# A change to a kernel

A Trainium2 kernel in raw Bass. Each change is traced through the code before it is run; then its result is given, and at the end why.

## The inputs

From the reference program:

~~~python
kernel_name = 'mk_conv_seq_d1_conv_nchw512_1da565'
_drawn_inputs = setup_inputs
def setup_inputs(seed: int = 0):
    np.random.seed(seed)
    _w = jnp.asarray
    def _rec_inputs():
        import jax
        import jax.numpy as jnp
        _gk = jax.random.key(seed)
        x = 7.22e-05 + 1 * jax.random.normal(jax.random.fold_in(_gk, 1), (16, 512, 32, 32), jnp.float32)
        return x
    x = _rec_inputs()
    def _L0_conv_setup():
        import jax, jax.numpy as jnp
        import numpy as np
        NUM_HEADS = 8
        NUM_GROUPS = 32
        EPS = 1e-05
        def group_norm(x, w, b):
            B, C, H, W = x.shape
            xg = x.reshape(B, NUM_GROUPS, -1)
            mean = xg.mean(axis=-1, keepdims=True)
            var = xg.var(axis=-1, keepdims=True)
            xg = (xg - mean) * jax.lax.rsqrt(var + EPS)
            return xg.reshape(B, C, H, W) * w[None, :, None, None] + b[None, :, None, None]
        key = jax.random.key(seed)
        ks = jax.random.split(key, 3)
        B, C, H, W = (16, 512, 32, 32)
        x = jax.random.normal(ks[0], (B, C, H, W), dtype=jnp.float32)
        norm_w = jnp.ones((C,), jnp.float32)
        norm_b = jnp.zeros((C,), jnp.float32)
        qkv_w = jax.random.normal(ks[1], (3 * C, C), dtype=jnp.float32) * C ** (-0.5)
        qkv_b = jnp.zeros((3 * C,), jnp.float32)
        proj_w = jax.random.normal(ks[2], (C, C), dtype=jnp.float32) * C ** (-0.5)
        proj_b = jnp.zeros((C,), jnp.float32)
        return {'x': x, 'norm_w': norm_w, 'norm_b': norm_b, 'qkv_w': qkv_w, 'qkv_b': qkv_b, 'proj_w': proj_w, 'proj_b': proj_b}
    _L0_conv_all = _L0_conv_setup()
    _L0_conv_in = {k: v for k, v in _L0_conv_all.items() if k in ('norm_w', 'norm_b', 'qkv_w', 'qkv_b', 'proj_w', 'proj_b', )}
    del _L0_conv_all
    return {
        "x": x,
        "L0_conv_norm_w": _L0_conv_in["norm_w"],
        "L0_conv_norm_b": _L0_conv_in["norm_b"],
        "L0_conv_qkv_w": _L0_conv_in["qkv_w"],
        "L0_conv_qkv_b": _L0_conv_in["qkv_b"],
        "L0_conv_proj_w": _L0_conv_in["proj_w"],
        "L0_conv_proj_b": _L0_conv_in["proj_b"],
    }
def setup_inputs(seed=0):
    import zlib
    import numpy as np
    out = dict(_drawn_inputs(seed))
    spreads = {'L0_conv_norm_w': (1.0, 0.2),
     'L0_conv_norm_b': (0.0, 0.1),
     'L0_conv_qkv_b': (0.0, 0.1),
     'L0_conv_proj_b': (0.0, 0.1)}
    factors = {}
    for name, (base, spread) in spreads.items():
        noise = np.random.default_rng([zlib.crc32(name.encode()), seed]).standard_normal(out[name].shape)
        drawn = base * np.exp(spread * noise) if base else spread * noise
        out[name] = jnp.asarray(drawn.astype(out[name].dtype))
    for name, factor in factors.items():
        out[name] = (out[name] * factor).astype(out[name].dtype)
    return out
~~~

## The kernel

This version passes the check below. Parts that the changes do not touch are left out, as marked.

~~~python
from contextlib import ExitStack
from dataclasses import dataclass
import numpy as np
import concourse.bass as bass
from concourse import mybir
ALU = mybir.AluOpType
ACT = mybir.ActivationFunctionType
AX_X = mybir.AxisListType.X
F32 = mybir.dt.float32
F16 = mybir.dt.float16
P = 128
GROUPS = 32
# ... lines 13 to 15 left out
STRIDE = 8
# ... lines 17 to 19 left out
class Step:
    loop: object
    k: int
    def __add__(self, n):
        return Step(self.loop, self.k + n)
    def __sub__(self, n):
        return Step(self.loop, self.k - n)
    def of_image(self):
        return Step(self.loop, self.k - self.k % 4)
    def at(self, a, b=0):
        return a * self.k + b if self.loop is None else self.loop * (STRIDE * a) + (a * self.k + b)
def build_attention_block(nc, x, norm_w, norm_b, qkv_w, qkv_b, proj_w, proj_b, ident_in, group_in, out):
    B, C, H, W = x.shape
    L = H * W
    HEADS = 8
    D = C // HEADS
    CT = C // P
    LT = L // P
    PAIRS = HEADS // 2
    T = B * PAIRS
    HALF = L // 2
    QT = HALF // P
    SLOTS = LT
    ROWS = 3 * C + C
    RT = ROWS // P
    AHEAD = CT + 2
    SCALE = float(D) ** -0.5
    assert D == 64 and HALF == 512 and CT == 4 and LT == 8 and PAIRS == CT and T % 2 == 0
    PERIODS = 4
    ROW = 32
    K0, K1, Q0, Q1, V0, V1, O0, O1 = range(8)
    FIRST = ((0, K0), (0, Q0), (0, K1), (0, Q1), (0, V0), (0, V1), (1, K0))
    RANK = {K0: 1, Q0: 2, K1: 3, Q1: 4}
    MAXES_AHEAD = 10
    x_tiles = x.rearrange("b (t p) h w -> (b t) p (h w)", p=P)
    out_tiles = out.rearrange("b (t p) h w -> (b t) p (h w)", p=P)
    value_rows = nc.dram_tensor("value_rows", [2, C], F32, kind="Internal").ap()
    neg_rows = nc.dram_tensor("neg_rows", [4, HALF], F32, kind="Internal").ap()
    inverse_sums = nc.dram_tensor("inverse_sums", [4, HALF], F32, kind="Internal").ap()
    with ExitStack() as ctx:
        def sb(name, shape, dt=F32):
            return ctx.enter_context(nc.sbuf_tensor(name, shape, dt))
        def sem(name):
            return ctx.enter_context(nc.semaphore(name))
# ... lines 64 to 67 left out
        h_hi = sb("h_hi", [P, 2 * CT, L], F16)
        h_lo = sb("h_lo", [P, 2 * CT, L], F16)
        o_hi = sb("o_hi", [P, 2 * PAIRS, L], F16)
        o_lo = sb("o_lo", [P, 2 * PAIRS, L], F16)
# ... lines 72 to 82 left out
        prob = [prob_all[:, i] for i in range(SLOTS)]
        key_sums_all = sb("key_sums_all", [P, 4, 2, HALF])
        key_sums = [[key_sums_all[:, 2 * par + i] for i in range(2)] for par in range(2)]
        z_rows = sb("z_rows", [P, HALF])
        z_cols = sb("z_cols", [P, 4, QT])
        z_inv = sb("z_inv", [P, 4, QT])
        denom = [sb(f"denom{i}", [P, HALF]) for i in range(2)]
        o_raw = [[sb(f"o_raw{par}{i}", [P, HALF]) for i in range(2)] for par in range(2)]
        ident = sb("ident", [P, P])
        group_mean = sb("group_mean", [P, P])
        ones = sb("ones", [P, 32])
# ... lines 94 to 101 left out
        bias = sb("bias", [P, RT])
        row_max = sb("row_max", [P, RT])
        row_scale = sb("row_scale", [P, RT])
# ... lines 105 to 110 left out
        g_mean = sb("g_mean", [P, AHEAD])
        dev = sb("dev", [P, AHEAD])
        dev2 = sb("dev2", [P, AHEAD])
        spread = sb("spread", [P, AHEAD])
        var_eps = sb("var_eps", [P, AHEAD])
        rstd = sb("rstd", [P, AHEAD])
# ... lines 117 to 128 stand in the diff
            return row_homes[t // 8][:, (t % 8) * C : (t % 8 + 4) * C].rearrange("p (t c) -> p t c", c=C)
        def x_home(m):
            home = (o_hi, o_lo)[m // CT][:, 2 * (m % CT) : 2 * (m % CT) + 2, :]
            return home.rearrange("p a l -> p (a l)").bitcast(F32)
        rows = key_sums_all[:, 0:2].rearrange("p i h l -> p (i h l)").rearrange("p (r c) -> p r c", r=4)
        NORM_W, NORM_B, V_BIAS, V_SCALE = range(4)
        tiles = [ctx.enter_context(nc.psum_tensor(f"tile{i}", [P, 2, HALF], F32)) for i in range(3)]
        pv = ctx.enter_context(nc.psum_tensor("pv", [P, HALF], F32))
        side = ctx.enter_context(nc.psum_tensor("side", [P, HALF], F32))
        turns = (side[:], pv[:])
# ... lines 139 to 162 left out
        s_qkhi = sem("s_qkhi")
        s_qklo = sem("s_qklo")
        s_vnew = sem("s_vnew")
# ... lines 166 to 168 left out
        s_out = sems("s_out")
# ... lines 170 to 172 left out
        s_pool = sem("s_pool")
        s_max = sem("s_max")
        s_maxed = sem("s_maxed")
# ... lines 176 to 178 left out
        s_sub = sem("s_sub")
        s_nbias = sem("s_nbias")
        s_z = sem("s_z")
        s_zrow = sem("s_zrow")
        s_zcols = sem("s_zcols")
        s_zinv = sem("s_zinv")
        s_zdram = sem("s_zdram")
        s_denom = sem("s_denom")
# ... lines 187 to 200 stand in the diff
                one(Step(None, k), before=k > 0, proj=k >= PAIRS)
            rounds = (T - AHEAD - PAIRS - 1) // STRIDE
# ... lines 203 to 211 stand in the diff
            ahead = t.loop is not None or k < T - 2
            proj = k >= PAIRS
            return [(t + 1, Q0) if qkv else None, (t + 1, V0) if qkv else None,
                    (t + 1, K1) if qkv else None, (t + 1, V1) if qkv else None,
                    (t + 1, Q1) if qkv else None, (t - PAIRS, O0) if proj else None,
                    (t + 2, K0) if ahead else None, (t - PAIRS, O1) if proj else None]
# ... lines 218 to 221 left out
        def side_before(t, b):
            groups = (side_groups(t - 1) if t.loop is not None or t.k > 0 else [(Step(None, 1), K0)]) + side_groups(t)[:b]
            return [g for g in groups if g][-1]
        def side_number(t, b):
            if t.loop is not None:
                return t.at(8, len(FIRST) - 2 * PAIRS + b)
# ... lines 228 to 237 stand in the diff
                sp.wait_ge(semaphore, value)
                sp.sem_inc(s_passed["sp"], 1)
            sp.dma_start(rows[:, NORM_W, :], norm_w.rearrange("(a c) -> a c", a=1).to_broadcast([P, C])).then_inc(s_setup_in, 16)
            sp.dma_start(rows[:, NORM_B, :], norm_b.rearrange("(a c) -> a c", a=1).to_broadcast([P, C])).then_inc(s_setup_in, 16)
            with nc.allow_non_contiguous_dma(reason="biases, once"):
                sp.dma_start(bias_in[:, 0 : RT - CT], qkv_b.rearrange("(t p) -> p t", p=P)).then_inc(s_setup_in, 16)
                sp.dma_start(bias_in[:, RT - CT : RT], proj_b.rearrange("(t p) -> p t", p=P)).then_inc(s_setup_in, 16)
            sp.dma_start(ident[:], ident_in).then_inc(s_setup_in, 16)
            sp.dma_start(group_mean[:], group_in).then_inc(s_setup_in, 16)
            for m in range(AHEAD):
                sp.dma_start(x_home(m), x_tiles[m, :, :]).then_inc(s_xn, 16)
            qkv_rows = qkv_w.rearrange("(t p) c -> p t c", p=P)
            for part in (2, 0, 1):
                sp.dma_start(w_rows(CT * part), qkv_rows[:, CT * part : CT * (part + 1), :]).then_inc(s_w_in[part], 16)
            sp.dma_start(w_rows(3 * CT), proj_w.rearrange("(t p) c -> p t c", p=P)).then_inc(s_w_in[3], 16)
            sp.wait_ge(s_vscale, 1)
            with nc.allow_non_contiguous_dma(reason="scales and biases, once"):
                sp.dma_start(value_rows[0, :].rearrange("(t p) -> p t", p=P), row_scale[:, 2 * CT : 3 * CT]).then_inc(s_vscale_out, 16)
                sp.dma_start(value_rows[1, :].rearrange("(t p) -> p t", p=P), bias[:, 2 * CT : 3 * CT]).then_inc(s_vscale_out, 16)
# ... lines 257 to 261 left out
            def spread_maxima(t, qh):
                wait_passed(s_mboth, t.at(2, qh + 1))
                rows_of = neg_rows[2 * qh : 2 * qh + 2, :]
                sp.dma_start(rows_of.rearrange("h (p j) -> p h j", j=QT), neg_both[qh][:]).then_inc(s_mdram[qh], 16)
                wait_passed(s_mdram[qh], t.at(16, 32))
                for h in range(2):
                    sp.dma_start(shift[qh][:, h, :], neg_rows[2 * qh + h : 2 * qh + h + 1, :].to_broadcast([P, HALF])).then_inc(s_shift[qh], 16)
            def sum_columns(t):
                wait_passed(s_zrow, t.at(1, 1))
                for row in range(4):
                    sp.dma_start(z_cols[:, row, :], z_rows[ROW * row : ROW * row + 1, :]).then_inc(s_zcols, 16)
            def denominators(t):
                wait_passed(s_zinv, t.at(1, 1))
                wait_passed(s_denom, t.at(64, 64))
                sp.dma_start(inverse_sums.rearrange("h (p j) -> p h j", j=QT), z_inv[:]).then_inc(s_zdram, 16)
                wait_passed(s_omul, t.at(2, 2))
                wait_passed(s_zdram, t.at(16, 32))
                for row in range(4):
                    qh, h = divmod(row, 2)
                    sp.dma_start(denom[qh][D * h : D * h + D, :], inverse_sums[row : row + 1, :].to_broadcast([D, HALF])).then_inc(s_denom, 16)
            def load_residual(o):
                wait_passed(s_y, o.at(2, 2))
                for qh in range(2):
                    sp.dma_start(x_res[qh][:], x_tiles[ds(o.at(1), 1), :, qh * HALF : (qh + 1) * HALF].rearrange("a p l -> p (a l)")).then_inc(s_res[qh], 16)
            def store(o, qh):
                wait_passed(s_y, o.at(2, 2 + qh + 1))
                sp.dma_start(out_tiles[ds(o.at(1), 1), :, qh * HALF : (qh + 1) * HALF].rearrange("a p l -> p (a l)"), y_tile[qh][:]).then_inc(s_out[qh], 16)
            spread_maxima(Step(None, 0), 0)
            def pair(t, par, before, qkv, ahead, norm, proj):
                if norm:
                    wait_passed(s_hlo, t.at(1, AHEAD))
# ... lines 293 to 297 left out
                if before:
                    denominators(t - 1)
                spread_maxima(t, 1)
                if proj:
                    load_residual(t - PAIRS)
                if qkv:
# ... lines 304 to 327 stand in the diff
        def _(pe):
            pe.wait_ge(s_setup_in, 16 * 6)
            def group_product(m, n=1):
                pe.wait_ge(s_stats, m.at(1, n))
                pe.matmul(tiles[2][:, 0, 0:n], group_mean[:], mean_var[:, 0:n, 0], start=True, stop=True).then_inc(s_gmean, n)
            def group_spread(m, n=1):
                pe.wait_ge(s_spread, m.at(1, n))
                pe.matmul(tiles[2][:, 0, 8 : 8 + n], group_mean[:], spread[:, 0:n], start=True, stop=True).then_inc(s_gvar, n)
            group_product(Step(None, 0), AHEAD)
            group_spread(Step(None, 0), AHEAD)
            pe.wait_ge(s_vareps, AHEAD)
            for t in range(RT):
                pe.wait_ge(s_wrow, t + 1)
                if t >= 2:
                    pe.wait_ge(s_wlo, t - 1)
                for c in range(CT):
# ... lines 344 to 352 stand in the diff
                    mm = pe.matmul(bank, w_lo[:, c, w0 : w0 + P], r_hi, start=False, stop=(c == CT - 1))
                return mm
            def value_products(of, slot, vh, bank):
                for lt in range(4 * vh, 4 * vh + 4):
                    dst = bank[:, (lt % 4) * P : (lt % 4 + 1) * P]
                    for c in range(CT):
# ... lines 359 to 362 left out
                        mm = pe.matmul(dst, hl, wh, start=False, stop=(c == CT - 1))
                return mm
            def side_read(target, group):
                if group in (V0, V1):
                    pe.wait_ge(s_vnew, target.at(2, group - V0 + 1))
                elif group in (O0, O1):
                    pe.wait_ge(s_yproj, target.at(2, group - O0 + 1))
                else:
                    pe.wait_ge(s_qklo, target.at(4, RANK[group]))
            def side_product(target, group, bank=side[:]):
                slot = CT * (target.k // CT % 2)
                of = target.k % CT
                if group in (V0, V1):
                    mm = value_products(of, slot, group - V0, bank)
                elif group in (O0, O1):
                    mm = projection_products(3 * C + P * of, o_hi, o_lo, slot, group - O0, bank)
                elif group in (K0, K1):
                    mm = projection_products(C + P * of, h_hi, h_lo, slot, group - K0, bank)
                else:
                    mm = projection_products(P * of, h_hi, h_lo, slot, group - Q0, bank)
                mm.then_inc(s_side_full, 1)
            def max_tile(par, qh, i, bank):
                j, kh = divmod(i, 2)
                for h in range(2):
                    r = slice(D * h, D * h + D)
                    mm = pe.matmul(bank[:, h, :], q_hi[par][r, qh * HALF + j : (qh + 1) * HALF : QT],
                                   k_hi[par][r, kh * HALF : (kh + 1) * HALF], start=True, stop=True)
                mm.then_inc(s_max, 1)
            def maximum(t, par, p, m, qkv):
# ... lines 392 to 409 left out
            def last_of_tile_2(t, p, qkv):
                if MAXES_AHEAD - LT + 4 * p + 2 < 8 or qkv:
                    pe.wait_ge(s_maxed, t.at(2 * LT, MAXES_AHEAD + 4 * p + 3))
                else:
                    pe.wait_ge(s_sub, t.at(2 * LT, 4 * p + 4))
            def scores(t, par, u, bank):
# ... lines 416 to 425 left out
                for h, r in enumerate(half_rows):
                    mm = pe.matmul(bank[:, h, :], k_lo[par][r, keys], q_hi[par][r, cols], start=False, stop=True)
                mm.then_inc(s_full, 1)
            def values(t, par, u):
                qh, kt = divmod(u, LT)
                if u == 0:
                    pe.wait_ge(s_vnew, t.at(2, 2))
                if kt == 0:
                    pe.wait_ge(s_oraw, t.at(2, qh + 1))
                pe.wait_ge(s_exp, t.at(2 * LT, u + 3))
                for h in range(2):
# ... lines 437 to 447 stand in the diff
                if use >= 2:
                    side_read(Step(None, FIRST[use - 2][0]), FIRST[use - 2][1])
                side_product(Step(None, target), group, turns[use % 2])
            pe.wait_ge(s_qkhi, 4)
            for n in range(MAXES_AHEAD):
                if n >= 3:
                    pe.wait_ge(s_maxed, n - 2)
                max_tile(0, n // 8, n % 8, tiles[n % 3])
            def side_of(t, k):
                if side_groups(t)[k]:
                    target, group = side_groups(t)[k]
                    if group in (Q0, K0):
                        pe.wait_ge(s_hlo, target.of_image().at(1, CT))
                    if group == O0:
                        pe.wait_ge(s_olo, t.of_image().at(2, 2))
                    side_read(*side_before(t, k))
                    side_product(target, group)
# ... lines 465 to 471 stand in the diff
                        pe.wait_ge(s_maxed, t.at(2 * LT, MAXES_AHEAD - 1))
                    else:
                        last_of_tile_2(t, p - 1, qkv)
                    if p == 1 and before:
                        pe.wait_ge(s_zrow, t.at(1))
                    if p == 2 and norm:
                        pe.wait_ge(s_spread, (t + AHEAD).at(1, 1))
# ... lines 479 to 484 stand in the diff
                    scores(t, par, u + 2, tiles[1])
                    maximum(t, par, p, 2, qkv)
                    for back in (4, 3, 2, 1):
                        if p > 0:
                            values(t, par, u - back)
                        elif before:
                            values(t - 1, 1 - par, 2 * LT - back)
                    maximum(t, par, p, 3, qkv)
                    pe.wait_ge(s_sub, t.at(2 * LT, u + 5))
# ... lines 494 to 500 stand in the diff
                    if p == 2 and norm:
# ... lines 502 to 575 stand in the diff
            act.sem_inc(s_oraw, 1)
            def normed_high(m, x_tile):
                act.wait_ge(s_xnorm, m.at(1, 1))
                act.sem_inc(s_passed["act"], 1)
                act.activation(h_hi[:, m.k % (2 * CT), :], x_tile, ACT.Copy).then_inc(s_hhi, 1)
            for m in range(AHEAD):
                normed_high(Step(None, m), x_home(m))
            for t in range(RT):
                act.wait_ge(s_wt, t + 1)
                act.activation(w_hi[:, :, t * P : (t + 1) * P], tiles[1 + t % 2][:, 0, :].rearrange("p (c r) -> p c r", c=CT),
                               ACT.Copy).then_inc(s_whi, 1)
            def side_out(use, target, group, bank=side[:]):
                par = target.k % 2
                act.wait_ge(s_side_full, use + 1)
                if group in (V0, V1):
                    vh = group - V0
                    act.activation(v[par][:, 4 * vh : 4 * vh + 4, :].rearrange("p t d -> p (t d)"), bank, ACT.Copy).then_inc(s_vnew, 1)
# ... lines 593 to 604 left out
            def projected(use, o, qh, bank=side[:]):
                r = 3 * CT + o.k % CT
                act.wait_ge(s_side_full, use + 1)
                act.wait_ge(s_out[qh], o.at(16, 16))
                act.activation(y_tile[qh][:], bank, ACT.Identity, bias=bias[:, r : r + 1], scale=row_scale[:, r : r + 1]).then_inc(s_yproj, 1)
            def exponentials(t, u):
                act.wait_ge(s_sub, t.at(2 * LT, u + 3))
                act.activation(prob[u % SLOTS], prob[u % SLOTS], ACT.Exp, bias=exp_bias[:, 0:1], scale=SCALE).then_inc(s_exp, 1)
            def spreads(m):
                act.wait_ge(s_gmean, m.at(1, 1))
                act.activation(neg_mean[:], tiles[2][:, 0, 0:1], ACT.Copy, scale=-1.0).then_inc(s_dve, 1)
                act.activation(dev[:, 0:1], tiles[2][:, 0, 0:1], ACT.Identity, bias=mean_var[:, 0, 0:1], scale=-1.0).then_inc(s_dve, 2)
                act.wait_ge(s_dve, m.at(3, 3))
                act.activation(spread[:, 0:1], dev[:, 0:1], ACT.Identity, bias=mean_var[:, 0, 1:2], scale=dev[:, 0:1]).then_inc(s_spread, 1)
            def variance(m):
                act.wait_ge(s_gvar, m.at(1, 1))
                act.activation(var_eps[:, 0:1], tiles[2][:, 0, 8:9], ACT.Identity, bias=eps[:, 0:1]).then_inc(s_vareps, 1)
            def normalise(m, x_tile):
                act.wait_ge(s_rstd, m.at(1, 1))
                act.activation(norm_bias[:], neg_mean[:], ACT.Copy, scale=rstd[:, 0:1]).then_inc(s_nbias, 1)
                act.wait_ge(s_nbias, m.at(1, 1 - AHEAD))
                act.activation(x_tile, x_tile, ACT.Identity, bias=norm_bias[:, 0:1], scale=rstd[:, 0:1]).then_inc(s_xnorm, 1)
            def output(t, qh):
                act.wait_ge(s_pv, t.at(2 * LT, SLOTS + LT * (qh + 1)))
# ... lines 629 to 638 stand in the diff
            for use, (target, group) in enumerate(FIRST):
                side_out(use, Step(None, target), group, turns[use % 2])
            def side_evacuated(t, k):
                if side_groups(t)[k]:
                    target, group = side_groups(t)[k]
                    if group >= O0:
                        projected(side_number(t, k), target, group - O0)
                    else:
                        side_out(side_number(t, k), target, group)
            def pair(t, par, before, qkv, ahead, norm, proj):
                for p in range(PERIODS):
                    if p == 2 and before:
                        output_high(t - 1, 0)
                        output_high(t - 1, 1)
                    exponentials(t, 4 * p)
                    side_evacuated(t, 2 * p)
                    exponentials(t, 4 * p + 1)
# ... lines 656 to 662 stand in the diff
                        output(t, 0)
                    if p == 2 and norm:
                        variance(t + AHEAD)
                    if p == 3 and norm:
                        normalise(t + AHEAD, x_norm[:])
# ... lines 668 to 695 stand in the diff
            def link(ins):
                chain[0] += 1
                ins.then_inc(s_setup_v, 1)
                dve.wait_ge(s_setup_v, chain[0])
            dve.sem_inc(s_y, 2)
            link(dve.memset(ones[:], 1.0))
# ... lines 702 to 706 left out
            dve.sem_inc(s_sub, 2)
            dve.wait_ge(s_setup_in, 16 * 6)
            def statistics(m, x_tiles_in):
                n = len(x_tiles_in)
                dve.wait_ge(s_xn, m.at(16, 16 * n))
                for i, x_tile in enumerate(x_tiles_in):
                    for half in range(2):
                        dve.bn_stats(stats[:, i, half, :], x_tile[:, half * HALF : (half + 1) * HALF]).then_inc(s_bn, 1)
# ... lines 715 to 790 left out
            def side_low(target, group, bank=side[:]):
                par = target.k % 2
# ... lines 793 to 802 left out
            def reduce_max(n, qh, i, bank):
                j, kh = divmod(i, 2)
                dve.wait_ge(s_max, n + 1)
                dve.tensor_reduce(neg_max[qh][:, :, j, kh], bank[:], AX_X, ALU.max, negate=True).then_inc(s_maxed, 1)
            def max_columns(t, qh):
                dve.wait_ge(s_maxed, t.at(16, 8 * qh + 8))
                dve.wait_ge(s_mdram[qh], t.at(16, 16))
                dve.tensor_reduce(neg_both[qh][:], neg_max[qh][:], AX_X, ALU.min).then_inc(s_mboth, 1)
            def shifted(t, u, bank):
                qh, kt = divmod(u, LT)
                if kt == 0:
                    dve.wait_ge(s_shift[qh], t.at(32, 32))
                dve.wait_ge(s_full, t.at(2 * LT, u + 1))
                dve.wait_ge(s_pv, t.at(2 * LT, u + 1))
                dve.wait_ge(s_pool, t.at(14, 7 * qh + max(kt, 1)))
                dve.tensor_tensor(prob[u % SLOTS], bank[:], shift[qh][:], ALU.add).then_inc(s_sub, 1)
            def inverses(t):
                dve.wait_ge(s_zcols, t.at(64, 128))
                dve.wait_ge(s_zdram, t.at(16, 16))
                dve.reciprocal(z_inv[:], z_cols[:]).then_inc(s_zinv, 1)
# ... lines 823 to 830 left out
            def maximum(t, p, m, qkv):
                step = MAXES_AHEAD - LT + 4 * p + m
                if step < 8 or qkv:
                    reduce_max(t.at(2 * LT, MAXES_AHEAD + 4 * p + m), 0 if 8 <= step < 16 else 1, step % 8, tiles[2 if m == 2 else 0])
                if step == 7:
                    max_columns(t, 1)
                if step == 15 and qkv:
                    max_columns(t + 1, 0)
# ... lines 839 to 849 stand in the diff
                    shifted(t, u + 2, tiles[1])
                    maximum(t, p, 2, qkv)
                    maximum(t, p, 3, qkv)
# ... lines 853 to 892 stand in the diff
            pool.sem_inc(s_pool, 7)
            pool.sem_inc(s_z, 2)
            pool.sem_inc(s_omul, 2)
            pool.sem_inc(s_zcols, 64)
            pool.sem_inc(s_zdram, 16)
            pool.sem_inc(s_denom, 64)
            pool.sem_inc(s_olo, 2)
            for i in range(2):
                pool.sem_inc(s_out[i], 16)
# ... lines 902 to 904 left out
            def normed_low(m, x_tile):
                pool.wait_ge(s_hhi, m.at(1, 1))
                hi, lo = (h[:, m.k % (2 * CT), :] for h in (h_hi, h_lo))
                pool.tensor_tensor(lo, x_tile, hi, ALU.subtract).then_inc(s_hlo, 1)
# ... lines 909 to 912 left out
            def add_keys(t, u):
                qh, kt = divmod(u, LT)
                if kt == 0:
                    return
                acc = key_sums[t.k % 2][qh]
                pool.wait_ge(s_exp, t.at(2 * LT, u + 3))
                if kt == 1:
                    pool.wait_ge(s_z, t.at(1, 1))
                    pool.tensor_tensor(acc, prob[u % SLOTS - 1], prob[u % SLOTS], ALU.add).then_inc(s_pool, 1)
                else:
                    pool.wait_ge(s_pool, t.at(14, 7 * qh + 7 + kt - 1))
                    pool.tensor_tensor(acc, acc, prob[u % SLOTS], ALU.add).then_inc(s_pool, 1)
            def add_residual(o, qh):
                pool.wait_ge(s_yproj, o.at(2, qh + 1))
                pool.wait_ge(s_res[qh], o.at(16, 16))
                pool.tensor_tensor(y_tile[qh][:], y_tile[qh][:], x_res[qh][:], ALU.add).then_inc(s_y, 1)
            def divide(t, qh):
                out = o_raw[t.k % 2][qh]
                pool.wait_ge(s_denom, t.at(64, 128))
                pool.wait_ge(s_oraw, t.at(2, qh + 2))
                pool.tensor_tensor(out[:], out[:], denom[qh][:], ALU.mult).then_inc(s_omul, 1)
            def output_low(t, qh):
                pool.wait_ge(s_ohi, t.at(2, qh + 1))
                lo, hi = (o[:, t.k % (2 * PAIRS), qh * HALF : (qh + 1) * HALF] for o in (o_lo, o_hi))
                pool.tensor_tensor(lo, o_raw[t.k % 2][qh][:], hi, ALU.subtract).then_inc(s_olo, 1)
            def pair(t, par, before, qkv, ahead, norm, proj):
                for p in range(PERIODS):
# ... lines 940 to 945 left out
                    for u in range(4 * p, 4 * p + 4):
                        add_keys(t, u)
                        if u == 5 and before:
                            divide(t - 1, 0)
                            divide(t - 1, 1)
                        if u == 8 and before:
                            output_low(t - 1, 0)
# ... lines 953 to 965 stand in the diff
    import concourse.bacc as _bacc
    from concourse import mybir as _mybir
    from concourse.bass_utils import run_bass_kernel_spmd as _run
    nc = _bacc.Bacc("TRN2", target_bir_lowering=False, num_devices=1)
    arrays, args = {}, []
# ... lines 971 to 983 left out
~~~

## The check

Each version is built for the chip and then run in the instruction-level simulator with its race detector on. The run must end, and the outputs must be finite and agree with the reference within bounds. A version can fail by a data race, a semaphore race, a deadlock, NaN or inf, wrong values, a read of memory that it has not written, or a refusal by the build. The simulator fills memory that was never written with NaN and refuses most reads of bytes that still belong to an earlier tile. The race detector takes semaphore waits and drains, with what follows from them, as order. Queue order serves between TensorE's matmuls and transposes, except in the row-tile case below; on another engine it does not order a compute instruction's write after an earlier compute instruction's read, whatever the distance. It also counts as data races, when nothing orders them, two engines on one PSUM bank and 32-partition quadrant, reads included; two matmuls from different row tiles of one tiling mode into one bank and quadrant; and two Pool instructions in which different Q7 cores both read or both write the same 16 partitions, the cores being counted from each operand's start partition. A wait on an engine's compute instruction covers its earlier compute instructions. Most reads of SBUF or PSUM bytes last written under another tensor's name are refused, padding included.

## Change 1, to the kernel above

~~~diff
--- before.py
+++ after.py
@@ -117,12 +117,6 @@
         minus_half = sb("minus_half", [P, AHEAD])
         row_homes = (prob_all[:, 0 : SLOTS // 2].rearrange("p a b l -> p (a b l)"),
                      prob_all[:, SLOTS // 2 :].rearrange("p a b l -> p (a b l)"))
-        def halves_of(home, c):
-            return home[:].rearrange("p a l -> p (a l)").bitcast(F32)[:, c * L : (c + 1) * L]
-        def last_x(c):
-            return halves_of(h_hi, c)
-        def last_y(c, qh):
-            return halves_of(h_lo, c)[:, qh * HALF : (qh + 1) * HALF]
         def w_row(t):
             return row_homes[t // 8][:, (t % 8) * C : (t % 8 + 1) * C]
         def w_rows(t):
@@ -187,14 +181,10 @@
         s_oraw = sem("s_oraw")
         s_omul = sem("s_omul")
         s_ohi = sem("s_ohi")
-        s_xlast = sem("s_xlast")
-        s_xbias = sem("s_xbias")
-        s_last = sem("s_last")
-        s_ylast = sem("s_ylast")
         s_olo = sem("s_olo")
         s_passed = {name: sem(f"s_passed_{name}") for name in ("sp", "act", "dve")}
         block = ctx.enter_context(nc.Block())
-        def steps(eng, pair, finish):
+        def steps(eng, pair, flush):
             def one(t, before=True, qkv=True, ahead=True, norm=True, proj=True):
                 pair(t, t.k % 2, before=before, qkv=qkv, ahead=ahead, norm=norm, proj=proj)
             for k in range(PAIRS + 1):
@@ -203,9 +193,9 @@
             with eng.Fori(0, rounds) as i:
                 for k in range(STRIDE):
                     one(Step(i, PAIRS + 1 + k))
-            for k in range(PAIRS + 1 + rounds * STRIDE, T - 1):
-                one(Step(None, k), ahead=k < T - 2, norm=k < T - AHEAD)
-            finish()
+            for k in range(PAIRS + 1 + rounds * STRIDE, T):
+                one(Step(None, k), qkv=k < T - 1, ahead=k < T - 2, norm=k < T - AHEAD)
+            flush()
         def side_groups(t):
             k = t.k if t.loop is None else PAIRS
             qkv = t.loop is not None or k < T - 1
@@ -228,10 +218,6 @@
             return len(FIRST) + sum(g is not None for k in range(t.k) for g in side_groups(Step(None, k))) + sum(
                 g is not None for g in side_groups(t)[:b])
         ALL_USES = len(FIRST) + 6 * T - 7 + 2 * (T - PAIRS)
-        LAST = Step(None, T - 1)
-        LAST_GROUPS = [(c, qh) for qh in range(2) for c in range(CT)]
-        last_banks = {(0, 0): tiles[1][:, 0, :], (1, 0): tiles[1][:, 1, :], (2, 0): tiles[2][:, 0, :], (3, 0): tiles[2][:, 1, :],
-                      (0, 1): tiles[0][:, 1, :], (1, 1): side[:], (2, 1): tiles[0][:, 0, :], (3, 1): pv[:]}
         @block.sync
         def _(sp):
             def wait_passed(semaphore, value):
@@ -304,24 +290,16 @@
                     spread_maxima(t + 1, 0)
                 if proj:
                     store(t - PAIRS, 0)
-            def finish():
-                store(LAST - 1 - PAIRS, 1)
-                spread_maxima(LAST, 1)
-                sum_columns(LAST - 1)
-                denominators(LAST - 1)
-                load_residual(LAST - PAIRS)
-                sp.wait_ge(s_vnew, 2 * T)
-                sp.wait_ge(s_qkhi, 4 * T)
-                for c in range(CT):
-                    sp.dma_start(last_x(c), x_tiles[T - PAIRS + c, :, :]).then_inc(s_xlast, 16)
-                for qh in range(2):
-                    store(LAST - PAIRS, qh)
-                sum_columns(LAST)
-                denominators(LAST)
-                for i, (c, qh) in enumerate(LAST_GROUPS):
-                    sp.wait_ge(s_ylast, i + 1)
-                    sp.dma_start(out_tiles[T - PAIRS + c, :, qh * HALF : (qh + 1) * HALF], last_y(c, qh)).then_inc(s_out[qh], 16)
-            steps(sp, pair, finish)
+            def flush():
+                last = Step(None, T - 1)
+                sum_columns(last)
+                store(last - PAIRS, 1)
+                denominators(last)
+                for k in range(T - PAIRS, T):
+                    load_residual(Step(None, k))
+                    for qh in range(2):
+                        store(Step(None, k), qh)
+            steps(sp, pair, flush)
             for i in range(2):
                 sp.wait_ge(s_out[i], 16 + 16 * T)
         @block.tensor
@@ -344,9 +322,9 @@
                     mm = pe.transpose(tiles[1 + t % 2][:, 0, c * P : (c + 1) * P], w_row(t)[:, c * P : (c + 1) * P], ident[:])
                 mm.then_inc(s_wt, 1)
             pe.wait_ge(s_wlo, RT)
-            def projection_products(w0, rhs_hi, rhs_lo, slot, half, bank, parts=range(CT)):
+            def projection_products(w0, rhs_hi, rhs_lo, slot, half, bank):
                 cols = slice(half * HALF, (half + 1) * HALF)
-                for c in parts:
+                for c in range(CT):
                     r_hi, r_lo = (r[:, slot + c, cols] for r in (rhs_hi, rhs_lo))
                     pe.matmul(bank, w_hi[:, c, w0 : w0 + P], r_hi, start=(c == 0), stop=False)
                     pe.matmul(bank, w_hi[:, c, w0 : w0 + P], r_lo, start=False, stop=False)
@@ -437,11 +415,11 @@
                     mm = pe.matmul(pv[D * h : D * h + D, :], v[par][:, kt, D * h : D * h + D], prob[u % SLOTS][:, h, :],
                                    start=(kt == 0), stop=(kt == LT - 1))
                 mm.then_inc(s_pv, 1)
-            def key_totals(t, par, bank):
+            def key_totals(t, par):
                 pe.wait_ge(s_pool, t.at(14, 21))
                 for row in range(4):
                     qh, h = divmod(row, 2)
-                    mm = pe.matmul(bank[ROW * row : ROW * row + ROW, 0, :], ones[:], key_sums[par][qh][:, h, :], start=True, stop=True)
+                    mm = pe.matmul(tiles[2][ROW * row : ROW * row + ROW, 0, :], ones[:], key_sums[par][qh][:, h, :], start=True, stop=True)
                 mm.then_inc(s_z, 1)
             pe.wait_ge(s_hlo, CT)
             for use, (target, group) in enumerate(FIRST):
@@ -465,7 +443,6 @@
             def pair(t, par, before, qkv, ahead, norm, proj):
                 for p in range(PERIODS):
                     u = 4 * p
-                    maximum(t, par, p, 0, qkv)
                     pe.wait_ge(s_sub, t.at(2 * LT, u + 2))
                     scores(t, par, u, tiles[1])
                     if p == 0:
@@ -479,6 +456,7 @@
                     if p == 3 and norm:
                         pe.wait_ge(s_vareps, (t + AHEAD).at(1, 1))
                     scores(t, par, u + 1, tiles[2])
+                    maximum(t, par, p, 0, qkv)
                     side_of(t, 2 * p)
                     maximum(t, par, p, 1, qkv)
                     pe.wait_ge(s_sub, t.at(2 * LT, u + 3))
@@ -494,7 +472,7 @@
                     scores(t, par, u + 3, tiles[1])
                     if p == 0 and before:
                         last_of_tile_2(t, p, qkv)
-                        key_totals(t - 1, 1 - par, tiles[2])
+                        key_totals(t - 1, 1 - par)
                     if p == 1 and norm:
                         last_of_tile_2(t, p, qkv)
                         group_product(t + AHEAD)
@@ -502,74 +480,20 @@
                         last_of_tile_2(t, p, qkv)
                         group_spread(t + AHEAD)
                     side_of(t, 2 * p + 1)
-            def last_totals():
-                pe.wait_ge(s_zrow, T - 1)
-                pe.wait_ge(s_pool, 7 + 14 * (T - 1) + 11)
-                sums = key_sums[1]
-                def rows_of(qh, h):
-                    return tiles[0][ROW * (2 * qh + h) : ROW * (2 * qh + h + 1), 0, :]
-                for h in range(2):
-                    pe.matmul(rows_of(0, h), ones[:], sums[0][:, h, :], start=True, stop=True)
-                for h in range(2):
-                    pe.matmul(rows_of(1, h), ones[:], sums[1][:, h, :], start=True, stop=False)
-                for u in range(13, 16):
-                    for h in range(2):
-                        mm = pe.matmul(rows_of(1, h), ones[:], prob[u % SLOTS][:, h, :], start=False, stop=(u == 15))
-                mm.then_inc(s_z, 1)
-            def last_products(c, qh, parts):
-                slot = CT * ((T - 1) // CT % 2)
-                return projection_products(3 * C + P * c, o_hi, o_lo, slot, qh, last_banks[c, qh], parts)
-            def finish():
-                first = 2 * LT * (T - 1)
-                for e in range(6):
-                    if e == 0:
-                        pe.wait_ge(s_maxed, first + MAXES_AHEAD)
-                        pe.wait_ge(s_sub, first + 2)
-                    if e >= 3:
-                        pe.wait_ge(s_maxed, first + MAXES_AHEAD + e - 2)
-                    max_tile(1, 1, 2 + e, tiles[e % 3])
-                    if e == 2:
-                        for u in range(2 * LT - 4, 2 * LT):
-                            values(LAST - 1, 0, u)
-                side_of(LAST, 5)
-                pe.wait_ge(s_maxed, first + 2 * LT - 2)
-                key_totals(LAST - 1, 0, tiles[0])
-                for b in range(LT):
-                    for e in range(2):
-                        if b == 0:
-                            pe.wait_ge(s_maxed, first + 2 * LT - 1 + e)
-                        else:
-                            pe.wait_ge(s_sub, first + 2 * b + e + 1)
-                        scores(LAST, 1, 2 * b + e, tiles[1 + e])
-                    if b == 0:
-                        side_of(LAST, 7)
-                    else:
-                        values(LAST, 1, 2 * b - 2)
-                        values(LAST, 1, 2 * b - 1)
-                values(LAST, 1, 2 * LT - 2)
-                values(LAST, 1, 2 * LT - 1)
-                last_totals()
-                pe.wait_ge(s_olo, 2 + 2 * (T - 2))
-                for c, qh in LAST_GROUPS:
-                    if (c, qh) == (0, 0):
-                        pe.wait_ge(s_sub, first + 2 * LT + 1)
-                    if (c, qh) == (2, 0):
-                        pe.wait_ge(s_sub, first + 2 * LT + 2)
-                    if (c, qh) == (1, 1):
-                        side_read(LAST - PAIRS, O1)
-                    if (c, qh) == (2, 1):
-                        pe.wait_ge(s_zrow, T)
-                    if (c, qh) == (3, 1):
-                        pe.wait_ge(s_oraw, 1 + 2 * T)
-                    last_products(c, qh, (0, 1))
-                pe.wait_ge(s_olo, 2 + 2 * (T - 1))
-                for c, qh in LAST_GROUPS:
-                    last_products(c, qh, (2,))
-                for c, qh in LAST_GROUPS:
-                    if c == 0:
-                        pe.wait_ge(s_olo, 2 + 2 * (T - 1) + qh + 1)
-                    last_products(c, qh, (3,)).then_inc(s_last, 1)
-            steps(pe, pair, finish)
+            def flush():
+                last = Step(None, T - 1)
+                for u in range(2 * LT - 4, 2 * LT):
+                    values(last, 1, u)
+                last_of_tile_2(last, PERIODS - 1, False)
+                key_totals(last, 1)
+                pe.wait_ge(s_olo, 2 + 2 * T)
+                side_read(Step(None, T - 1 - PAIRS), O1)
+                for c in range(CT):
+                    for group in (O0, O1):
+                        if c > 0:
+                            side_read(Step(None, T - PAIRS + c - 1), group)
+                        side_product(Step(None, T - PAIRS + c), group, turns[group % 2])
+            steps(pe, pair, flush)
         @block.scalar
         def _(act):
             act.sem_inc(s_exp, 2)
@@ -629,10 +553,10 @@
                 if t.loop is not None or t.k > 0:
                     act.wait_ge(s_olo, t.at(2, qh - 1))
                 act.activation(o_raw[t.k % 2][qh][:], pv[:], ACT.Copy).then_inc(s_oraw, 1)
-            def total_rows(t, bank):
+            def total_rows(t):
                 act.wait_ge(s_z, t.at(1, 3))
                 act.wait_ge(s_zcols, t.at(64, 64))
-                act.activation(z_rows[:], bank[:, 0, :], ACT.Copy).then_inc(s_zrow, 1)
+                act.activation(z_rows[:], tiles[2][:, 0, :], ACT.Copy).then_inc(s_zrow, 1)
             def output_high(t, qh):
                 act.wait_ge(s_omul, t.at(2, qh + 3))
                 act.activation(o_hi[:, t.k % (2 * PAIRS), qh * HALF : (qh + 1) * HALF], o_raw[t.k % 2][qh][:], ACT.Copy).then_inc(s_ohi, 1)
@@ -656,7 +580,7 @@
                     exponentials(t, 4 * p + 2)
                     if p == 0 and before:
                         output(t - 1, 1)
-                        total_rows(t - 1, tiles[2])
+                        total_rows(t - 1)
                     if p == 1 and norm:
                         spreads(t + AHEAD)
                     if p == 2:
@@ -668,28 +592,16 @@
                         normed_high(t + AHEAD, x_norm[:])
                     exponentials(t, 4 * p + 3)
                     side_evacuated(t, 2 * p + 1)
-            def finish():
-                output(LAST - 1, 1)
-                side_evacuated(LAST, 5)
-                total_rows(LAST - 1, tiles[0])
-                for b in range(LT):
-                    if b == 5:
-                        output(LAST, 0)
-                    exponentials(LAST, 2 * b)
-                    exponentials(LAST, 2 * b + 1)
-                    if b == 0:
-                        side_evacuated(LAST, 7)
+            def flush():
+                last = Step(None, T - 1)
+                output(last, 1)
+                total_rows(last)
                 for qh in range(2):
-                    output_high(LAST - 1, qh)
-                output(LAST, 1)
-                total_rows(LAST, tiles[0])
-                act.wait_ge(s_xlast, 16 * CT)
-                for c in range(CT):
-                    r = 3 * CT + c
-                    act.activation(last_x(c), last_x(c), ACT.Identity, bias=bias[:, r : r + 1]).then_inc(s_xbias, 1)
-                for qh in range(2):
-                    output_high(LAST, qh)
-            steps(act, pair, finish)
+                    output_high(last, qh)
+                for k in range(T - PAIRS, T):
+                    for qh in range(2):
+                        projected(ALL_USES + 2 * (k - T + PAIRS) + qh, Step(None, k), qh, turns[qh])
+            steps(act, pair, flush)
         @block.vector
         def _(dve):
             chain = [0]
@@ -839,11 +751,11 @@
             def pair(t, par, before, qkv, ahead, norm, proj):
                 for p in range(PERIODS):
                     u = 4 * p
-                    maximum(t, p, 0, qkv)
                     if p == 1 and before:
                         inverses(t - 1)
                     shifted(t, u, tiles[1])
                     shifted(t, u + 1, tiles[2])
+                    maximum(t, p, 0, qkv)
                     maximum(t, p, 1, qkv)
                     if side_groups(t)[2 * p]:
                         side_low(*side_groups(t)[2 * p])
@@ -853,40 +765,9 @@
                     shifted(t, u + 3, tiles[1])
                     if norm and p == 0:
                         statistics(t + AHEAD, [x_norm[:]])
-            def divide(t, qh):
-                out = o_raw[t.k % 2][qh]
-                dve.wait_ge(s_denom, t.at(64, 128))
-                dve.wait_ge(s_oraw, t.at(2, qh + 2))
-                dve.tensor_tensor(out[:], out[:], denom[qh][:], ALU.mult).then_inc(s_omul, 1)
-            def output_low(t, qh):
-                dve.wait_ge(s_ohi, t.at(2, qh + 1))
-                lo, hi = (o[:, t.k % (2 * PAIRS), qh * HALF : (qh + 1) * HALF] for o in (o_lo, o_hi))
-                dve.tensor_tensor(lo, o_raw[t.k % 2][qh][:], hi, ALU.subtract).then_inc(s_olo, 1)
-            def finish():
-                first = 2 * LT * (T - 1)
-                for e in range(6):
-                    reduce_max(first + MAXES_AHEAD + e, 1, 2 + e, tiles[e % 3])
-                max_columns(LAST, 1)
-                for u in range(2 * LT):
-                    shifted(LAST, u, tiles[1 + u % 2])
-                    if u == 6:
-                        inverses(LAST - 1)
-                for qh in range(2):
-                    divide(LAST - 1, qh)
-                for qh in range(2):
-                    output_low(LAST - 1, qh)
-                inverses(LAST)
-                for qh in range(2):
-                    divide(LAST, qh)
-                for qh in range(2):
-                    output_low(LAST, qh)
-                for i, (c, qh) in enumerate(LAST_GROUPS):
-                    r = 3 * CT + c
-                    dve.wait_ge(s_last, i + 1)
-                    dve.wait_ge(s_xbias, c + 1)
-                    dve.scalar_tensor_tensor(last_y(c, qh), last_banks[c, qh], row_scale[:, r : r + 1],
-                                             last_x(c)[:, qh * HALF : (qh + 1) * HALF], ALU.mult, ALU.add).then_inc(s_ylast, 1)
-            steps(dve, pair, finish)
+            def flush():
+                inverses(Step(None, T - 1))
+            steps(dve, pair, flush)
         @block.gpsimd
         def _(pool):
             pool.sem_inc(s_pv, SLOTS)
@@ -953,13 +834,15 @@
                             output_low(t - 1, 1)
                         if u == 10 and norm:
                             inverse_spread(t + AHEAD)
-            def finish():
-                add_residual(LAST - 1 - PAIRS, 1)
-                for u in range(13):
-                    add_keys(LAST, u)
+            def flush():
+                add_residual(Step(None, T - 1 - PAIRS), 1)
                 for qh in range(2):
-                    add_residual(LAST - PAIRS, qh)
-            steps(pool, pair, finish)
+                    divide(Step(None, T - 1), qh)
+                    output_low(Step(None, T - 1), qh)
+                for k in range(T - PAIRS, T):
+                    for qh in range(2):
+                        add_residual(Step(None, k), qh)
+            steps(pool, pair, flush)
 _INS = ["x", "L0_conv_norm_w", "L0_conv_norm_b", "L0_conv_qkv_w", "L0_conv_qkv_b", "L0_conv_proj_w", "L0_conv_proj_b"]
 def kernel(**inputs):
     import numpy as _np
~~~

### Trace

1. Hunks, in order.
   - `halves_of`, `last_x`, `last_y` go: F32 views of `h_hi` and `h_lo`.
   - Semaphores `s_xlast`, `s_xbias`, `s_last`, `s_ylast` go.
   - `steps`: the tail now runs to `range(..., T)` with `qkv=k < T - 1`, then `flush()`.
   - `LAST`, `LAST_GROUPS`, `last_banks` go.
   - SP: `finish` becomes `flush` (z_cols, inverse_sums, denom, x_res, out).
   - PE: the `parts` and `bank` arguments go; `maximum(..., 0)` moves behind `scores(u + 1)`; `flush` uses pv, tiles[2], side.
   - ACT: `total_rows` is fixed on tiles[2]; `flush`.
   - DVE: `maximum(..., 0)` moves behind two `shifted`; its divide and output_low go; `flush` is one `inverses`.
   - Pool: `flush` holds divide, output_low and add_residual.

2. Trip counts. T = 16*4 = 64, AHEAD = 6, rounds = (64-6-4-1)//8 = 6. The first trips are k = 0..4, the loop covers 5..52, the tail 53..63. Norm stops at k = 58, ahead at 62, qkv at 63. Each pair runs exactly once, and the last has par 1.

3. The move of maximum 0: does PE order still match DVE order? PE: scores u (tiles[1]), scores u+1 (tiles[2]), max 0 (tiles[0]), side, max 1 (tiles[0]), scores u+2, max 2 (tiles[2]), max 3 (tiles[0]), scores u+3. DVE: shifted u, shifted u+1, max 0, max 1, side_low, shifted u+2, max 2, max 3, shifted u+3. The orders of scores and maxima agree, and the maxima keep their mutual order, so the s_max numbers 16t+10+4p+m are unchanged. The waits inside PE `maximum` are in lines left out; what they guard for m = 0 (tiles[0], last read by the previous max 3) is not disturbed by scores in tiles[1] and tiles[2].

4. Can the move close a cycle? `shifted(u+1)` needs s_pv >= 16t+u+2. With the initial 8 this means values through u-7; the previous period's PE block already did through u-5. The wait `s_sub, t.at(2*LT, u+3)` needs sub u, which DVE does before max 0. At p = 1 DVE waits in `inverses(t-1)` before shifted 4. That needs zcols, hence `total_rows(t-1)`, hence `key_totals` at PE's end of p = 0, which needs max 2 of p = 0 and no later DVE work. No cycle. Shift for u = 8 comes from step 7 (p = 1, m = 1), still ahead of it; shift for the next pair comes from step 15 (p = 3, m = 1).

5. tiles[2] before scores u+1. At p = 0 the wait is s_maxed >= 16t+9, which is n = 16t+8, the previous m = 2; at t = 0 it is n = 8, and 8 % 3 = 2. At p = 1 `last_of_tile_2(t,0,...)` waits 16t+13, and `s_zrow >= t` covers total_rows(t-1). Both guards precede the write.

6. Pair 63 with qkv False: do any waits starve? Step = 2+4p+m. Steps 2..7 run on DVE because `step < 8`; steps 8 and up do not. `last_of_tile_2(t,0,False)` waits s_maxed 16t+13, which step 4 supplies. For p = 1 the test 8 < 8 fails, so it waits s_sub 16t+8, which is shifted 5 with the initial 2 added. Both arrive. That PE skips the same steps lies in lines left out; its qkv argument is the same one. `max_columns(t+1,0)` is guarded by qkv, and so is SP's `spread_maxima(t+1,0)`.

7. Side groups in pair 63: only b = 5 (59,O0) and b = 7 (59,O1). `side_before(63,5)` finds (58,O1), since pair 62 has K0 absent; `side_before(63,7)` finds (59,O0). The O0 wait is s_olo >= 2*60+2, all pairs below 60. ACT and PE use the same `side_groups`.

8. PE flush. values 12..15 of pair 63 use par 1, which the last period left undone. `last_of_tile_2(last,3,False)`: 16 < 8 fails, so s_sub >= 16*63+16, i.e. shifted 13, the last tiles[2] reader. key_totals waits s_pool 14*63+21 = 903; initial 7 + 14*64 = 903. It writes four column strips at partitions 0, 32, 64, 96 of one bank, and `total_rows` reads all 128, so no partition is unwritten.

9. ACT flush. `output(last,1)` waits s_pv 16*63+24 = 8+16*64; met. o_raw reuse waits s_olo 2*63 = 126: initial 2 plus 124 through pair 61. total_rows waits s_z 66 = 2+64 and s_zcols 64*64 = 64+64*63. Both are reached.

10. SP and DVE flush. sum_columns waits s_zrow 64. It overwrites z_cols: is the read by inverses(62) over? `denominators(62)` in pair 63 waited s_zinv on the same sequencer, so yes. inverses(63) waits s_zcols 63*64+128 = 64+64*64, and s_zdram 16*64 before rewriting z_inv. denominators(63): s_zinv 64; s_denom 64*64 protects inverse_sums from the earlier broadcasts; s_omul 2*63+2 = 128, i.e. divide(62) done, protects denom.

11. Pool flush. add_residual(59,1) waits s_yproj 120, given by side_evacuated(63,7); SP's `store(59,1)` waits s_y 122 = 2+120. divide waits s_denom 63*64+128 and s_oraw 126+qh+2, with initial 1 giving 1+126+qh+1. output_high waits s_omul 126+qh+3; output_low waits the matching s_ohi. Pool runs divide 0, low 0, divide 1, low 1 and ACT runs high 0, high 1, so the chain advances. Every Pool operand starts at partition 0, so the core split does not vary, the hazard the Trainium skill's GPSIMD page warns of.

12. Projections of pairs 60..63. PE waits s_olo 2+2*64 = 130, so o_lo is complete; o_hi is too, since output_low waits s_ohi. Bank question: O0 = 6 takes turns[0] = side, O1 = 7 takes turns[1] = pv; ACT reads turns[qh], the same. First use of side: `side_read(59,O1)` waits s_yproj 120. First use of pv: ACT's last read, output(63,1), gave s_oraw, then divide, high, low, so 130 covers it. Later uses wait s_yproj of the previous pair with the same group. The Trainium skill's PSUM page counts cross-engine access per bank and quadrant as a collision; these waits separate ACT and PE on both banks.

13. Use numbers: 7 + 5*63 + 62 + 2*60 = 504, and ALL_USES = 7 + 384 - 7 + 120 = 504. `projected(ALL_USES + 2*(k-60)+qh)` runs 504..511, matching eight side_products.

14. Output loop. load_residual(60) waits s_y 122, the last read of x_res. projected(60,0) waits s_out[0] 976 = 16+16*60, so y_tile is free. add_residual(60,0) waits s_yproj 121 and s_res 16*61. store waits s_y 123 and 124. k = 63 repeats it with s_y 129 and 130. The final wait 16+16*64 is met by 64 stores per half. A DMA count is never overlapped, since the next store hangs on s_out through ACT and s_y.

15. Removed aliases: nobody else uses `last_x` or the four semaphores, and rows, w_rows and x_home remain. `projection_products` has no caller left with `parts`.

16. Weighing: no fault found. The riskiest new access is the flush write into pv, closed by `pe.wait_ge(s_olo, 2 + 2 * T)`; the remaining doubt is the left-out waits in PE `maximum` for the moved m = 0. The forecast is a pass.

Verdict before the run: it passes the check (chance of passing: 90 in 100).

### Result

The version failed with a data race.

~~~text
PsumBankConflict: PSUM bank conflict (core 0): PE WRITE(tile1) and the earlier DVE READ(tile1) both use PSUM bank 2, partitions 0-31, and nothing orders them: the earlier instruction is DVE instruction #134 and engine PE is only synchronized with DVE instructions through #133.
Prior Instruction I-14467 : DVE TensorReduce wait:S[s_max]>=8 out=[dt.float32@neg_max0_set+7:[[16, 128], [8, 2]]] in=[dt.float32@tile1_set:[[1024, 128], [512, 2], [1, 512]]] op=AluOpType.max axis=AxisListType.X negate=True  update:S[s_maxed]++1
Current Instruction I-1694 :  PE Matmult wait:S[s_qklo]>=4 out=[dt.float32@tile1_set:[[1024, 128], [1, 512]]] in=[dt.float16@q_hi0_set:[[1024, 64], [1, 512]], dt.float16@k_hi0_set:[[1024, 64], [1, 128]]] start_tensor_calc=True stop_tensor_calc=False tile_size=(64, 128) tile_position=(0, 0) 
~~~

## Trying a fix

The message sets DVE's `TensorReduce` with `s_max` >= 8, the maximum n = 7 in `tiles[7 % 3]`, against the first PE matmul of `scores(t, par, 0, tiles[1])` of pair 0, which waits `s_qklo` >= 4. The opening loop's last wait, at n = 9, is `s_maxed` >= 7, so PE knows only n = 0..6. The wait `s_sub` >= 2 is met by the initial 2. The `s_maxed` >= 9 wait guards tiles[2] and comes after `scores` 0. Moving `maximum(t, par, p, 0, qkv)` behind `scores(t, par, u + 1, tiles[2])` exposed this: its left-out wait likely covered n = 9, hence n = 7. A repair needs `s_maxed` >= 8 before pair 0. Later pairs find only scores in tiles[1], covered by `s_sub`, so one wait after the opening loop suffices.

~~~diff
--- before.py
+++ after.py
@@ -432,4 +432,5 @@
                     pe.wait_ge(s_maxed, n - 2)
                 max_tile(0, n // 8, n % 8, tiles[n % 3])
+            pe.wait_ge(s_maxed, MAXES_AHEAD - 2)
             def side_of(t, k):
                 if side_groups(t)[k]:
~~~

`MAXES_AHEAD - 2` is 8, the count that the read of n = 7 supplies, so the first write of scores into tiles[1] follows it. `max_columns` for half 0 already needs those eight maxima before the first `shifted` can have its shift, so the wait should add no cycle. No semaphore count changes. The risk left is a second fault from the moved maximum, hidden until now behind lines left out. Chance of passing: 88 in 100.

The patched version passed the check.

The run confirms that the ordering of PE after the eighth maximum was missing, and that no second fault hid behind it; the patched version was not run on a chip. It cures the fault: the wait stands once, after the opening loop, asks for exactly that count and keeps the whole change. What the moved call waited for is a guess at left-out lines, which the run does not settle.

## Why change 1 failed

The deciding rule is the checker's: a PE write and a DVE read of one PSUM bank and quadrant need a wait between them. Before the change the call `maximum(t, par, p, 0, qkv)` stood ahead of the first `scores` and is the likely protector.

A chip could be harmed: the Trainium skill's PSUM page gives a simultaneous TensorE write and VectorE read of one bank and quadrant as a hardware error with wrong data. Not run there.

The trace in hindsight. Step 3 let the fault through. It closed the move with the claim that what the m = 0 waits guard, `tiles[0]`, "is not disturbed by scores in tiles[1] and tiles[2]". That assumed a wait on `s_maxed` orders only its own tile. The count is shared, so a wait for 8 or more on it also orders PE after reduction 7 in `tiles[1]`.

Step 5 then audited only "tiles[2] before scores u+1" and never asked who last read `tiles[1]` before the first `scores`. It did use t = 0 for n = 8, one tile too late in the count.

The printed lines were enough to raise the question, though the waits at the head of `scores` are left out: `tiles[n % 3]`, `n - 2` and the initial `s_sub` are all shown. The arithmetic in steps 2, 4, 6, 8 and 13 recounts correctly. Step 7 gives a wrong reason for a right result: (58,O1) ends pair 62's list whether or not K0 is absent. The trace did not name this fault, and the patched version showed no second one.

To carry over. When a call that waits on a shared counter is moved behind a write, recount at the first trip as well as the later ones, with initial increments included, which earlier accesses the remaining waits cover: those of the bytes written and, in PSUM, those of the same bank and quadrant.
